# A change to a kernel

A Trainium2 kernel in raw Bass. Each change is traced through the code before it is run; then its result is given, and at the end why.

## The inputs

From the reference program:

~~~python
kernel_name = 'mk_vit_tower_d4_tok_img1024_r4_58a3f1'
~~~

The reference program's inputs, by name, type and shape:

~~~text
x: float32 [16, 3, 96, 96]
L0_tok_W: float32 [256, 768]
L0_tok_b: float32 [256]
L0_attn_A: float32 [256, 256]
L0_attn_B: float32 [256, 256]
L0_attn_C: float32 [256, 256]
L0_attn_gamma: float32 [256]
L0_attn_beta: float32 [256]
L0_ffn_rms_w: float32 [256]
L0_ffn_gate_w: float32 [8, 256]
L0_ffn_W1: float32 [8, 256, 1024]
L0_ffn_b1: float32 [8, 1024]
L0_ffn_W2: float32 [8, 1024, 256]
L0_ffn_b2: float32 [8, 256]
L1_attn_W_in: float32 [256, 512]
L1_attn_W_x: float32 [256, 288]
L1_attn_W_dt: float32 [256, 256]
L1_attn_b_dt: float32 [256]
L1_attn_A_log: float32 [256, 16]
L1_attn_D_param: float32 [256]
L1_attn_W_out: float32 [256, 256]
L1_attn_ln_g: float32 [256]
L1_attn_ln_b: float32 [256]
L1_ffn_gate_W: float32 [256, 4]
L1_ffn_gate_b: float32 [4]
L1_ffn_W1: float32 [4, 256, 256]
L1_ffn_b1: float32 [4, 256]
L1_ffn_g1: float32 [4, 256]
L1_ffn_be1: float32 [4, 256]
L1_ffn_W2: float32 [4, 256, 256]
L1_ffn_b2: float32 [4, 256]
L1_ffn_g2: float32 [4, 256]
L1_ffn_be2: float32 [4, 256]
L2_attn_w_up: float32 [1024, 256]
L2_attn_b_up: float32 [1024]
L2_attn_conv_w: float32 [512, 1, 4]
L2_attn_conv_b: float32 [512]
L2_attn_skip: float32 [512]
L2_attn_w_f: float32 [128, 4, 4]
L2_attn_w_i: float32 [128, 4, 4]
L2_attn_w_h: float32 [128, 4, 4]
L2_attn_w_down: float32 [256, 512]
L2_attn_b_down: float32 [256]
L2_ffn_gate_w: float32 [8, 256]
L2_ffn_w1: float32 [8, 256, 704]
L2_ffn_w2: float32 [8, 704, 256]
L2_ffn_w3: float32 [8, 256, 704]
L2_ffn_sw1: float32 [256, 384]
L2_ffn_sw2: float32 [384, 256]
L2_ffn_sw3: float32 [256, 384]
L3_attn_nu_log: float32 [128]
L3_attn_theta_log: float32 [128]
L3_attn_gamma_log: float32 [128]
L3_attn_B_re: float32 [128, 256]
L3_attn_B_im: float32 [128, 256]
L3_attn_C_re: float32 [256, 128]
L3_attn_C_im: float32 [256, 128]
L3_attn_D: float32 [256, 256]
L3_ffn_sg: float32 [704, 256]
L3_ffn_su: float32 [704, 256]
L3_ffn_sd: float32 [256, 704]
L3_ffn_rg: float32 [7, 704, 256]
L3_ffn_ru: float32 [7, 704, 256]
L3_ffn_rd: float32 [7, 256, 704]
L3_ffn_wr: float32 [7, 256]
L3_ffn_rb: float32 [7]
~~~

## The kernel

This version passes the check below. Parts that the changes do not touch are left out, as marked.

~~~python
from contextlib import ExitStack
import numpy as np
import concourse.bass as bass
from concourse import mybir
F32 = mybir.dt.float32
BF16 = mybir.dt.bfloat16
I32 = mybir.dt.int32
U32 = mybir.dt.uint32
ALU = mybir.AluOpType
ACT = mybir.ActivationFunctionType
AX = mybir.AxisListType
NB, L = 16, 36
T = NB * L
D = 256
KD = D // 128
TT = 128
NT = (T + TT - 1) // TT
LAST = T - TT * (NT - 1)
TILE_N = [TT] * (NT - 1) + [LAST]
PAIRS = [(0, 2), (2, 2), (4, 1)]
TH = T // 2
# ... lines 22 to 24 left out
E = 8
# ... lines 26 to 28 left out
NS = 16
# ... lines 30 to 38 left out
SB, HB = 128, 64
# ... lines 40 to 42 left out
KINDS = {"ffn0": "SSSP" + "SP" * 2 + "SSSS" + "P", "ffn2": "SSPP" + "SP" * 5 + "SP" + "P", "ffn3": "SSPP" + "SP" * 5 + "SP"}
FIXED_S = {"ffn0": 3, "ffn2": 2, "ffn3": 2}
LASTS = {"ffn0": 1, "ffn2": 1, "ffn3": 0}
NBLK = {n: len(k) for n, k in KINDS.items()}
# ... lines 47 to 51 left out
def slot_of(name, b):
# ... lines 53 to 56 left out
    at = free_blocks(name, KINDS[name][b]).index(b)
# ... lines 58 to 104 left out
def tower(nc, patches, w_tok, w_rnn, w_moe0, b2_moe0, w_in, w_x, w_dt, w_out, w_l1, be2_l1, w_up, w_gates, w_down,
# ... lines 106 to 108 left out
    with ctx:
# ... lines 110 to 112 left out
        def sem(name):
            if name not in sems:
                sems[name] = ctx.enter_context(nc.semaphore(name))
            return sems[name]
        PS = ctx.enter_context(nc.psum_tensor("PS", [128, 8, 512], F32))
# ... lines 118 to 133 left out
        H = sb("H", [TT, NT, D])
        XH = sb("XH", [TT, NT, D])
        XT = sb("XT", [128, KD, NT * TT])
        TMP = sb("TMP", [TT, NT, D])
        YT = sb("YT", [128, KD, T])
        ident = sb("ident", [128, 128])
# ... lines 140 to 154 left out
        wx_s = sb("wx_s", [128, KD, D + 2 * NS])
# ... lines 156 to 179 left out
        def part(at, *shape):
            n = int(np.prod(shape))
            assert at + n <= ARENA, (at + n, ARENA)
            names = "abcd"[:len(shape)]
            if len(shape) == 1:
                return arena[:, at:at + n]
            return arena[:, at:at + n].rearrange(f"p ({' '.join(names)}) -> p {' '.join(names)}",
                                                 **dict(zip(names, shape)))
# ... lines 188 to 201 left out
        def numbers(i):
            at = 5 * E * i
            return (tri[0:1, 5, 2 * MAXB * i:2 * MAXB * (i + 1)].rearrange("p (b v) -> p b v", v=2),
                    tri[0:1, 2, 40 + MAXB * i:40 + MAXB * (i + 1)],
                    tri[:, 6, at:at + 2 * E].rearrange("p (v e) -> p v e", v=2), tri[:, 6, at + 2 * E:at + 3 * E],
                    tri[:, 6, at + 3 * E:at + 4 * E], tri[:, 6, at + 4 * E:at + 5 * E])
        tab = {n: numbers(i) for i, n in enumerate(NBLK)}
# ... lines 209 to 224 left out
        wbuf += [part(o, WLEN), wsh]
        keep = sb("keep", [TT, 2, NT])
        patch_s = part(0, PATCH_K, T)
        wtok_s = take(PATCH_K, D)
        HN = take(KD, T)
        h_z = take(KD, 2, TT)
        assert PATCH_K * T <= WLEN
        U1 = KD * T
# ... lines 233 to 247 stand in the diff
        diagD = part(18 * U1 + T + KD * NS, KD, 128)
        n1 = part(0, NT, D)
        n1T = part(NT * D, KD, NT * TT)
        eu = part(NT * D + KD * NT * TT, 2, NT, D)
        r1, nmr1, r2, nmr2 = (sb(n, [TT, NT]) for n in ("r1", "nmr1", "r2", "nmr2"))
        U2 = KI * T
        xm = part(0, KI, T)
        zz = part(U2, KI, T)
        o2 = max(2 * U2, 2 * NT * D + KD * T + 2 * NT * D)
        wup_s = part(o2, KD, 2 * INNER)
        wg_s = part(o2 + 2 * 2 * INNER, 3, KI, 128)
        wdn_s = part(o2 + 2 * 2 * INNER + 3 * KI * 128, KI, D)
        wds_s = part(o2 + 2 * 2 * INNER + 3 * KI * 128 + KI * D, KI, D)
        o2 += 2 * 2 * INNER + 3 * KI * 128 + 2 * KI * D
        ac = part(o2, KI, T)
        df = part(o2 + U2, KI, T)
        fi = part(o2 + 2 * U2, KI, 2, T)
        def HP(m):
            return PS[:, 2 * ((m + 2) % 4):2 * ((m + 2) % 4) + 2, 0:TH]
        def GP(m, g):
            at = 4 * ((m + 1) % 2) + 2 * g
            return PS[:, at:at + 2, 0:TH]
        def SP_(m):
            return PS[:, 2 * (m % 2):2 * (m % 2) + 2, 0:TH]
        x_small = [wrnn_s[0:HB, :, :, :].rearrange("p a k d -> p (a k) d"), TMP[0:HB, :, :]]
        cosT, sinT, ncosg, cosg, sing = (sb(n, [128, L]) for n in ("cosT", "sinT", "nsinT", "cosg", "sing"))
# ... lines 274 to 276 left out
        lt = [part(i * T, T) for i in range(10)]
# ... lines 278 to 283 left out
        n_, u_, w_, x_ = 0, [0, 0], [0] * 4, [0, 0]
# ... lines 285 to 314 left out
        def seqs_of(q, b0, n_b, l0, n_l):
            w_ = PAIRS[q][1] * TILE_N[PAIRS[q][0]]
            at = L * b0 + l0 - TT * PAIRS[q][0]
# ... lines 318 to 321 left out
        def inner(x):
            return x.rearrange("p (b l) -> p b l", l=L)[:, :, 1:L]
# ... lines 324 to 326 left out
        def _(sp):
            def load(dst, src, name):
                sp.dma_start(dst, src).then_inc(sem("ld_" + name), 16)
# ... lines 330 to 346 left out
            sp.dma_start(wsh[:, 0:sum(HLEN["ffn0"])], w_moe0[0]).then_inc(sem("w3"), 16)
# ... lines 348 to 350 left out
            sp.wait_ge(sem("pool_const"), 2)
            for at in range(0, XROWS, SB):
                sp.dma_start(x_slots[at:at + SB, :], zrow[:, :]).then_inc(sem("slots_zero"), 16)
            for at in UNSENT:
                sp.dma_start(y_slots[at:at + SB, :], zrow[:, :]).then_inc(sem("slots_zero"), 16)
            def expert_blocks(name, w):
                s = STAGE[name]
                nb, at = NBLK[name], BLK0[name]
                def expert_of(b):
                    return sp.value_load(eid[0:1, bass.ds(b, 1)], min_val=0, max_val=NEXP[name] - 1)
                def load_block(b, e):
                    n_ = sum(HLEN[name])
                    src = w[bass.ds(e, 1), :, :].rearrange("e p n -> (e p) n")
                    sp.dma_start(weights_of(name, b)[:, 0:n_], src).then_inc(sem(f"w{RING[name][b % 4]}"), 16)
                def load_rows():
# ... lines 366 to 372 left out
                    for b in range(sent, nb):
                        sp.dma_start(rows_of(name, b), x_slots[slot_of(name, b):slot_of(name, b) + SB, :]).then_inc(sem("x1"), 16)
# ... lines 375 to 379 left out
                def run():
                    sp.wait_ge(sem("eid_ready"), s + 1)
                    for b in range(FIXED_S[name], 4):
                        if name == "ffn2" and b == 3:
                            sp.wait_ge(sem("scattered"), 16 * SCAT[s])
                            load_rows()
                            sp.wait_ge(sem("sdown"), 2 * CS)
                        load_block(b, expert_of(b))
                    if name != "ffn2":
                        sp.wait_ge(sem("scattered"), 16 * SCAT[s])
                        load_rows()
                    for b in range(4, sent):
                        e = expert_of(b)
                        sp.wait_ge(sem("downd"), 2 * (b - 4) + (2 * at + 2))
                        load_block(b, e)
                return begin, run
            sp.wait_ge(sem("tm_ready"), NT)
            begin, run = expert_blocks("ffn0", w_moe0)
            begin()
            sp.wait_ge(sem("bias_split"), 2)
            for i in range(3):
                sp.dma_start(bias_p[i:i + 1, :], bias_t[:, i, :]).then_inc(sem("bias_rows"), 16)
            run()
            sp.wait_ge(sem(f"row0{NT - 1}"), 16)
            sp.wait_ge(sem("downd"), 2 * BLK0["ffn2"])
            load(wl1_s, w_l1, "l1f")
            load(be2_s[:, :], be2_l1, "l1f")
            load(wsh[:, 0:SH2], w_sh2, "sh2")
            sp.wait_ge(sem("bc_rows"), 2)
# ... lines 409 to 423 stand in the diff
            load(wup_s, w_up, "l2a")
            load(wg_s, w_gates, "l2a")
            load(wdn_s, w_down, "l2a")
            sp.wait_ge(sem("tm_ready"), 6 * NT)
            begin, run = expert_blocks("ffn2", w_moe2)
            begin()
            load(wx0[:, :], w_moe2[E - 1], "last")
            run()
            sp.wait_ge(sem("downd"), 2 * BLK0["ffn3"])
            sp.wait_ge(sem(f"row1{NT - 1}"), 16)
# ... lines 434 to 436 left out
            sp.wait_ge(sem("tm_ready"), 8 * NT)
            run()
            out_v = out.rearrange("b l d -> (b l) d")
            for j in range(NT):
                sp.wait_ge(sem("out_tile"), j + 1)
                sp.dma_start(out_v[TT * j:TT * j + TILE_N[j], :], tile(H, j)).then_inc(sem("stored"), 16)
            sp.wait_ge(sem("stored"), 16 * NT)
        @block.tensor
        def _(pe):
            def mm(out_, l, r, start=True, stop=True):
                return nc.tensor.matmul(out_, l, r, start=start, stop=stop, skip_group_check=True)
# ... lines 448 to 450 left out
            def keep_warm(turns, bank=7, root=None):
                with pe.Fori(0, turns):
                    idle_products(4, bank)
                if root:
                    pe.wait_ge(sem("var_ready"), root)
                    idle_products(5, bank)
            def transpose_x(name):
                s = SUB[name]
                for j in range(NT):
                    pe.wait_ge(sem("xh_ready"), NT * s + j + 1)
                    n_ = TILE_N[j]
                    for d in range(KD):
                        at = PAIRS[j // 2][1] * n_ * d + TT * (j % 2)
# ... lines 464 to 484 left out
            def routed(name):
                at, nb = BLK0[name], NBLK[name]
# ... lines 487 to 505 left out
                def up(b, p, x, kind):
# ... lines 507 to 510 left out
                    if x == 0:
                        pe.wait_ge(sem("xbT"), b + (at + 1))
# ... lines 513 to 530 left out
                def down(b, p, x, kind):
                    pe.wait_ge(sem("hid2"), 2 * b + (2 * at + x + 1))
                    if x == 0:
                        pe.wait_ge(sem("y_sb"), b + (at + 1))
# ... lines 535 to 546 left out
                def joined(b, p, first):
                    pe.wait_ge(sem("y_sb"), b + (at + 1 + 2))
# ... lines 549 to 651 left out
            def tsl(j):
                return slice(TT * j, TT * j + TILE_N[j])
# ... lines 654 to 681 left out
            def rnn_step(t):
                def product(m, k, width=TT // 2):
                    at = NB * (t // 2)
# ... lines 685 to 706 left out
            pe.wait_ge(sem("rnn_kept"), L)
            token_products("attn0", lambda k, j: HN[:, k, tsl(j)], KD, lambda k: wrnn_s[:, 2, k, :])
            def combined_weights():
# ... lines 710 to 716 left out
                for q in range(KD):
                    for m in range(KD):
                        last = mm(PS[:, 1, D * q:D * (q + 1)], wx_s[:, m, 128 * q:128 * (q + 1)], winT[:, m, :], m == 0, m == KD - 1)
                last.then_inc(sem("wc_psum"), 1)
                for k in range(KD):
                    for m in range(KD):
                        last = mm(PS[:, 2, 2 * NS * k:2 * NS * (k + 1)], winT[:, m, 128 * k:128 * (k + 1)],
                                  wx_s[:, m, D:D + 2 * NS], m == 0, m == KD - 1)
                last.then_inc(sem("wc_psum"), 1)
                pe.wait_ge(sem("wc_copied"), 2)
                for k in range(KD):
                    for q in range(KD):
                        last = mm(PS[:, 3, D * k:D * (k + 1)], wx_s[:, q, 128 * k:128 * (k + 1)], wdt_s[:, q, :], q == 0, q == KD - 1)
                last.then_inc(sem("wc_psum"), 1)
            combined_weights()
            keep_warm(6, root=4)
# ... lines 733 to 736 left out
            keep_warm(2)
            ranks("ffn0")
            keep_warm(3)
            routed("ffn0")
            keep_warm(4, 3, root=5)
            transpose_x("attn1")
            pe.wait_ge(sem("xt_ready"), 3 * SUB["attn1"] + 3)
            def from_xt(outs, w_of, done):
                for h in range(2):
                    for k in range(KD):
                        last = mm(outs[h], w_of(k), XT[:, k, hsl(h)], k == 0, k == KD - 1)
                last.then_inc(sem(done), 1)
            for m in range(KD):
                from_xt([PS[:, 4 + 2 * m + h, 0:TH] for h in range(2)], lambda k: wdt_s[:, k, 128 * m:128 * (m + 1)], "dt_psum")
            from_xt([PS[0:2 * NS, h, 0:TH] for h in range(2)], lambda k: wx_s[:, k, D:D + 2 * NS], "bc_psum")
            for m in range(2 * KD):
# ... lines 753 to 772 stand in the diff
            keep_warm(12, root=7)
            transpose_x("ffn1")
            gate_logits("ffn1")
            def bias_of(bank, q, i):
                j, n = PAIRS[q]
                b_ = bias_p[:, None, i * D:(i + 1) * D].to_broadcast([128, n, D])
                mm(PS[:, bank, 0:n * D].rearrange("p (j d) -> p j d", d=D), ones_b[:, :], b_, True, False)
            def first_products(e):
                for q in range(len(PAIRS)):
# ... lines 782 to 784 left out
                for q, (j0, n) in enumerate(PAIRS):
                    for j in range(j0, j0 + n):
                        z = PS[:, q, (j % 2) * D:(j % 2 + 1) * D]
                        for k in range(KD):
                            last = mm(z, XT[:, k, TT * j:TT * (j + 1)], wl1_s[:, 0, e, k, :], False, k == KD - 1)
                    last.then_inc(sem("e1_z1"), 1)
            def n1_transposes(e):
                for q, (j0, n) in enumerate(PAIRS):
# ... lines 793 to 796 left out
                    for d in range(KD):
                        for j in range(j0, j0 + n):
                            n_ = TILE_N[j]
                            at = n * n_ * d + TT * (j % 2)
                            last = nc.tensor.transpose(PS[:, 3 + 4 * (i % 2), at:at + n_],
                                                       n1[0:n_, j, 128 * d:128 * (d + 1)], ident[0:n_, 0:n_])
                    last.then_inc(sem("e1_t"), 1)
            def second_products(e):
                for q in range(len(PAIRS)):
# ... lines 806 to 808 left out
                for q, (j0, n) in enumerate(PAIRS):
# ... lines 810 to 815 left out
            def second_shifts():
# ... lines 817 to 822 left out
                for j in range(NT):
                    mm(TM(j), combT[:, tsl(j)], be2_s[:, :]).then_inc(sem("tm_ready"), 1)
# ... lines 825 to 909 left out
            for j in range(NT):
# ... lines 911 to 916 left out
                mm(TM(j), lt[9][:, tsl(j)], wlru_s[:, 3, :], False, True).then_inc(sem("tm_ready"), 1)
# ... lines 918 to 926 left out
        def _(act):
# ... lines 928 to 955 left out
            def gate_exp(name):
                g = GATES[name]
                act.wait_ge(sem("gate_shifted"), g + 1)
                nc.scalar.activation(ge[:, :, :], gl[:, :, :], ACT.Exp).then_inc(sem("gate_exp"), 1)
            def place_copies(name, b, bank):
# ... lines 961 to 964 left out
                nc.scalar.activation(placeT[i][:, 4 * TT:T], PS[:, bank + 2 if name == "ffn0" else bank + 1, 0:T - 4 * TT],
                                     ACT.Copy).then_inc(sem("placeT"), 1)
            def routed(name):
                at, nb = BLK0[name], NBLK[name]
                two_in = name != "ffn0"
                def x_copy(b, p, kind):
                    act.wait_ge(sem("xt_t"), b + (at + 1))
# ... lines 972 to 975 left out
                    else:
                        for d in range(KD):
                            last = nc.scalar.activation(xbT[p][:, d, 0:n_], PS[:, 7 - p, SB * d:SB * d + n_], ACT.Copy,
                                                        scale=col("rms_w", d))
                        last.then_inc(sem("xbT"), 1)
                def silu(b, p, x, kind):
                    act.wait_ge(sem("upd"), 2 * b + (2 * at + x + 1))
# ... lines 983 to 992 left out
                def y_copy(b, hb, p, kind):
                    act.wait_ge(sem("downd"), 2 * b + (2 * at + 2))
# ... lines 995 to 1002 left out
                def y_store(b, p, kind):
                    act.wait_ge(sem("y_sb"), b + (at + 1 + 2))
                    if b >= nb - LASTS[name]:
                        act.sem_inc(sem(f"y{p}"), 16)
# ... lines 1007 to 1044 left out
            nc.scalar.activation(lru_c[:, 0:1], col("nu"), ACT.Exp).then_inc(sem("lru_a"), 1)
            nc.scalar.activation(lru_c[:, 2:3], col("theta"), ACT.Exp).then_inc(sem("lru_a"), 1)
            nc.scalar.activation(lru_c[:, 3:4], col("gamma"), ACT.Exp).then_inc(sem("lru_a"), 1)
            act.wait_ge(sem("lru_a"), 3)
            nc.scalar.activation(lru_c[:, 1:2], lru_c[:, 0:1], ACT.Exp, scale=-1.0).then_inc(sem("lru_a"), 1)
# ... lines 1050 to 1065 left out
            nc.scalar.activation(winT, PS[:, 0, :].rearrange("p (m i) -> p m i", m=KD), ACT.Copy).then_inc(sem("wc_copied"), 1)
            square_root()
            act.wait_ge(sem("wc_psum"), 3)
            nc.scalar.activation(wx_s[:, :, 0:D], PS[:, 1, :].rearrange("p (q i) -> p q i", q=KD), ACT.Copy)\
                .then_inc(sem("wc_copied"), 1)
            nc.scalar.activation(wx_s[:, :, D:D + 2 * NS], PS[:, 2, 0:KD * 2 * NS].rearrange("p (k c) -> p k c", k=KD), ACT.Copy)\
                .then_inc(sem("wc_copied"), 1)
            act.wait_ge(sem("wc_psum"), 4)
            nc.scalar.activation(wdt_s[:, :, :], PS[:, 3, :].rearrange("p (k f) -> p k f", k=KD), ACT.Copy)\
# ... lines 1075 to 1077 left out
            act.sem_inc(sem("y_sb"), 2)
            act.sem_inc(sem("y0"), 16)
            act.sem_inc(sem("y1"), 16)
            routed("ffn0")
            xt_copy("attn1")
            nc.scalar.activation(A_s[:, :, :], colv[:, COL["A_log"]:COL["A_log"] + KD * NS]
                                 .rearrange("p (k n) -> p k n", k=KD), ACT.Exp).then_inc(sem("A_exp"), 1)
            for m in range(KD):
                act.wait_ge(sem("dt_psum"), m + 1)
                nc.scalar.activation(hs_[:, 1, m].rearrange("p (h t) -> p h t", h=2), PS[:, 4 + 2 * m:6 + 2 * m, 0:TH], ACT.Abs,
                                     bias=col("b_dt", m)).then_inc(sem("dt_abs"), 1)
                act.wait_ge(sem("dt_abs"), m + 1)
                nc.scalar.activation(hs_[:, 0, m], hs_[:, 1, m], ACT.Exp, scale=-1.0).then_inc(sem("dt_e"), 1)
            act.wait_ge(sem("bc_psum"), 1)
            for h in range(2):
                nc.scalar.activation(bc_s[0:2 * NS, TH * h:TH * (h + 1)], PS[0:2 * NS, h, 0:TH], ACT.Copy)\
                    .then_inc(sem("bc_rows"), 1)
            def xz_copy(m):
                act.wait_ge(sem("xz_psum"), m + 1)
                dst = xs[:, m, :] if m < 2 else zs[:, m - 2, :]
# ... lines 1098 to 1118 stand in the diff
            act.wait_ge(sem("combT_psum"), GATES["ffn1"] + 1)
            nc.scalar.activation(combT[0:E, 0:3 * TT], PS[0:E, 3, 0:3 * TT], ACT.Copy)
            nc.scalar.activation(combT[0:E, 3 * TT:T], PS[0:E, 7, 0:T - 3 * TT], ACT.Copy).then_inc(sem("combT_ready"), 1)
            for e in range(E1 + 1):
                if e < E1:
                    square_root()
                    act.wait_ge(sem("e1_r1"), e + 1)
                    for j in range(NT):
                        if e:
                            act.wait_ge(sem("e1_t"), 3 * e)
                        n_ = TILE_N[j]
                        ins = nc.scalar.activation(n1[0:n_, j, :], PS[0:n_, j // 2, (j % 2) * D:(j % 2 + 1) * D],
                                                   ACT.Identity, bias=nmr1[0:n_, j:j + 1], scale=r1[0:n_, j:j + 1])
                        if j % 2 or j == NT - 1:
                            ins.then_inc(sem("e1_n1"), 1)
                    for q, (j, n) in enumerate(PAIRS):
                        i = 3 * e + q
                        w_ = n * TILE_N[j]
# ... lines 1137 to 1139 left out
                        for d in range(KD):
                            last = nc.scalar.activation(n1T[:, d, TT * j:TT * j + w_],
                                                        PS[:, 3 + 4 * (i % 2), w_ * d:w_ * (d + 1)], ACT.Relu,
                                                        bias=col("be1", e * KD + d), scale=col("g1", e * KD + d))
                        last.then_inc(sem("e1_h"), 1)
                if e:
# ... lines 1146 to 1148 left out
                    for j in range(NT):
                        if f >= 2:
                            act.wait_ge(sem("e1_add"), 3 * (f - 2) + j // 2 + 1)
                        n_ = TILE_N[j]
                        ins = nc.scalar.activation(eu[0:n_, f % 2, j, :], PS[0:n_, 4 + j // 2, (j % 2) * D:(j % 2 + 1) * D],
                                                   ACT.Identity, bias=nmr2[0:n_, j:j + 1], scale=r2[0:n_, j:j + 1])
                        if j % 2 or j == NT - 1:
                            ins.then_inc(sem("e1_u"), 1)
# ... lines 1157 to 1170 left out
            def hidden_copy(m):
                act.wait_ge(sem("h_psum"), m + 1)
                nc.scalar.activation(two(df[:, m, :]), HP(m), ACT.Copy).then_inc(sem("hidden_act"), 1)
# ... lines 1174 to 1189 left out
            for m in range(KI):
# ... lines 1191 to 1194 left out
                nc.scalar.activation(fi[:, m], fi[:, m], ACT.Exp, scale=-1.0).then_inc(sem("g_exp"), 1)
                act.wait_ge(sem("g_exp"), m + 1)
                nc.scalar.activation(fi[:, m], fi[:, m], ACT.Ln, bias=1.0).then_inc(sem("g_ln"), 1)
            nc.scalar.preload_act_table(ACT.Sigmoid)
            act.wait_ge(sem("gates_read"), KI)
            for m in range(KI):
# ... lines 1201 to 1205 left out
                for g, sign in ((0, 1.0), (1, -1.0)):
                    nc.scalar.activation(fi[:, m, g], xm[:, m, :], ACT.Sigmoid, scale=sign).then_inc(sem("sig"), 1)
# ... lines 1208 to 1219 left out
        def _(pool):
# ... lines 1221 to 1230 left out
            def step(ins, n):
                ins.then_inc(sem("bias_step"), 1)
# ... lines 1233 to 1237 left out
            def dispatch(name, choices):
# ... lines 1239 to 1242 left out
                for k in range(choices):
                    for j in range(NT):
                        pool.indirect_dma_start(x_slots, bass.IndirectOffsetOnAxis(ap=posu[0:TILE_N[j], k, j:j + 1], axis=0),
                                                tile(XH, j), None).then_inc(sem("scattered"), 16)
            def collect(name, choices):
# ... lines 1248 to 1250 left out
                    pool.wait_ge(sem(f"y{p}"), 16 * (last + 1))
                for j in range(NT):
                    if name == "ffn3" and j:
                        pool.wait_ge(sem("ssilu"), SHN["ffn3"] + CH2 + j + 1)
                    for k in range(choices):
                        pool.indirect_dma_start(Yg[0:TILE_N[j], k, j * D:(j + 1) * D], None, y_slots[0:SLOTS[name], :],
                                                bass.IndirectOffsetOnAxis(ap=posu[0:TILE_N[j], k, j:j + 1], axis=0))\
                            .then_inc(sem(f"row{k}{j}"), 16)
# ... lines 1259 to 1272 stand in the diff
                    u = pair(eu[:, e % 2], q)
                    nc.gpsimd.tensor_tensor(u, u, row("g2", D, e)[0:TILE_N[j], None, :].to_broadcast([TILE_N[j], n, D]), ALU.mult)\
                        .then_inc(sem("e1_ug"), 1)
            for m in range(KI):
                pool.wait_ge(sem("g_ln"), m + 1)
                nc.gpsimd.tensor_tensor(fi[:, m, 0], fi[:, m, 0], fi[:, m, 1], ALU.subtract).then_inc(sem("ln_diff"), 1)
                pool.wait_ge(sem("gates_psum"), m + 1)
                pool.wait_ge(sem("z_read"), m + 1)
# ... lines 1281 to 1286 left out
        def _(dve):
            v = nc.vector
            chain = [0]
            def link(ins):
                chain[0] += 1
                ins.then_inc(sem("dve_step"), 1)
                dve.wait_ge(sem("dve_step"), chain[0])
            def mark(ins):
                chain[0] += 1
                ins.then_inc(sem("dve_step"), 1)
            def join():
                dve.wait_ge(sem("dve_step"), chain[0])
# ... lines 1299 to 1330 left out
            def gates(name, second, over_chosen, bias=None):
# ... lines 1332 to 1352 left out
                if second:
                    ins = v.tensor_tensor(mks[:, :, :], msk[:, 0], msk[:, 1], ALU.add)
                else:
                    ins = v.tensor_copy(mks[:, :, :], msk[:, 0])
                if name in STAGE:
                    ins.then_inc(sem("masks"), 1)
# ... lines 1359 to 1371 left out
            def placed_rows(name, i):
# ... lines 1373 to 1377 left out
                for j in range(NT):
                    ins = v.tensor_scalar(one_hot[i - n][0:TILE_N[j], j, :], tri[0:TILE_N[j], 4, :],
# ... lines 1380 to 1383 left out
                    else:
                        ins.then_inc(sem("one_hot"), 1)
# ... lines 1386 to 1397 left out
            def chosen_rows(name, b):
                at_ = HB * (b % 2)
                for j in range(NT):
                    ins = v.tensor_scalar(one_hot[b // 2][0:TILE_N[j], j, at_:at_ + HB], tri[0:TILE_N[j], 4, 0:HB], cnt[0:TILE_N[j], b, j:j + 1],
# ... lines 1402 to 1404 left out
                    else:
                        ins.then_inc(sem("one_hot"), 1)
# ... lines 1407 to 1476 left out
            def side_tiles(tm0, n, tiles=range(NT)):
                for j in tiles:
# ... lines 1479 to 1482 left out
                    ins = v.tensor_tensor(tile(H, j), tile(H, j), TM(j), ALU.add)
                    if j < tiles[-1]:
                        mark(ins)
                    else:
                        ins.then_inc(sem("side_added"), 1)
# ... lines 1488 to 1504 left out
            def routed(name):
                at, nb = BLK0[name], NBLK[name]
                part_chunk = HU[name][1] // 128 * SB
                link(v.memset(hid_b[1][64:128, part_chunk:3 * SB], 0.0))
                def emit(b, hb, p, kind, before, after):
                    n_ = SB if kind == "P" else HB
                    for x in range(2):
                        dve.wait_ge(sem("silu2"), 2 * b + (2 * at + x + 1 - 2 * NBLK["ffn0"]))
                        full = HU[name][x] // 128 * SB
                        ins = v.tensor_tensor(firsts(hid_b[x][:, 0:full], n_), firsts(sg_s[x][:, 0:full], n_),
                                              firsts(PS[:, 2 * x + 1, 0:full], n_), ALU.mult)
                        if full < 3 * SB:
                            ins = v.tensor_tensor(hid_b[x][0:64, full:full + n_], sg_s[x][0:64, full:full + n_],
                                                  PS[64:128, 2 * x, full:full + n_], ALU.mult)
                        ins.then_inc(sem("hid2"), 1)
# ... lines 1520 to 1525 left out
            def collect(name, choices, uses):
                for j in range(NT - 1):
                    collect_tile(name, j, choices, uses)
                for q, (j, n) in enumerate(PAIRS):
# ... lines 1530 to 1535 left out
                    ins = v.tensor_tensor(pair(H, q), pair(H, q),
                                          PS[0:TILE_N[j], (4, 6, 7)[q], 0:n * D].rearrange("p (j d) -> p j d", d=D), ALU.add)
                    if name == "ffn0" and n == 1:
                        ins.then_inc(sem("side_added"), 1)
# ... lines 1540 to 1550 left out
            dve.sem_inc(sem("xt_pad"), 1)
# ... lines 1552 to 1594 left out
            dve.sem_inc(sem("xt_ready"), 1)
            dve.sem_inc(sem("h_zero"), 1)
# ... lines 1597 to 1629 left out
            while n < L - 1:
                w = min(n, L - 1 - n)
# ... lines 1632 to 1645 left out
            link(v.memset(lam[:, :].rearrange("p (b l) -> p b l", l=L)[:, :, 0:1], 0.0))
            link(v.tensor_scalar(lam[:, :], lam[:, :], c_(1), None, ALU.mult))
            collect("ffn0", 1, (1, 0))
            def residual(tm0):
                for q in range(len(PAIRS)):
                    tile_in(tm0, 2 * q)
                    link(v.tensor_tensor(pair(H, q), pair(H, q), TM2(q), ALU.add))
                    for j in range(PAIRS[q][0], PAIRS[q][0] + PAIRS[q][1]):
                        tile_stats(tile(H, j), j)
            layer_norm_h()
            for d in range(KD):
                last = v.tensor_scalar(diagD[:, d, :], ident[:, :], col("D_param", d), None, ALU.mult)
# ... lines 1658 to 1664 stand in the diff
                                col("b_dt", m), 0.0, ALU.add, ALU.max).then_inc(sem("dt_relu"), 1)
                dve.wait_ge(sem("dt_e"), m + 1)
                v.tensor_scalar(u[:, m], ee[:, m], 1.0, None, ALU.add).then_inc(sem("dt_u"), 1)
                dve.wait_ge(sem("dt_u"), m + 1)
                link(v.scalar_tensor_tensor(ee[:, m], u[:, m], 1.0, ee[:, m], ALU.subtract, ALU.subtract))
                dve.wait_ge(sem("dt_relu"), m + 1)
# ... lines 1671 to 1713 stand in the diff
            y_tail = PS[:, 2, 0:KD * (T - Y_CUT)].rearrange("p (k t) -> p k t", k=KD)
            v.tensor_tensor(ys[:, :, Y_CUT:T], y_tail, zs[:, :, Y_CUT:T], ALU.mult).then_inc(sem("ys_ready"), 1)
            normed_residual(3 * NT, "ln_g", "ln_b")
            layer_norm_h()
            v.memset(n1T[:, :, T:NT * TT], 0.0).then_inc(sem("n1_pad"), 1)
            gates("ffn1", True, True, "gate_b1")
            def add_pairs(e, stats_too=False):
                for q, (j0, n) in enumerate(PAIRS):
                    dve.wait_ge(sem("e1_ug"), 3 * e + q + 1)
# ... lines 1723 to 1728 left out
            def product_norm(ready, e, bank, scale, shift, done, weight=None):
                for j in range(NT):
                    dve.wait_ge(sem(ready), 3 * e + j // 2 + 1)
                    mark(v.bn_stats(tile(stats, j), PS[0:TILE_N[j], bank + j // 2, (j % 2) * D:(j % 2 + 1) * D]))
# ... lines 1733 to 1736 left out
                rsqrt(scale[:, :], mv[:, :, 1], LN_EPS)
                if weight is not None:
                    link(v.tensor_tensor(scale[:, :], scale[:, :], weight, ALU.mult))
                v.scalar_tensor_tensor(shift[:, :], mv[:, :, 0], -1.0, scale[:, :], ALU.mult, ALU.mult)\
# ... lines 1741 to 1743 left out
            for e in range(E1 + 1):
                if e < E1:
                    product_norm("e1_z1", e, 0, r1, nmr1, "e1_r1")
                if e == 0:
                    for q in range(len(PAIRS)):
# ... lines 1749 to 1766 left out
            for m in range(KI):
                dve.wait_ge(sem("x_read"), m + 1)
                link(v.tensor_scalar(df[:, m, :], xm[:, m, :], col("conv_w", 4 * m + 3), col("conv_b", m), ALU.mult, ALU.add))
                for back in range(1, 4):
                    xv = xm[:, m, :].rearrange("p (b l) -> p b l", l=L)[:, :, 0:L - back]
                    dv = df[:, m, :].rearrange("p (b l) -> p b l", l=L)[:, :, back:L]
                    ins = v.scalar_tensor_tensor(dv, xv, col("conv_w", 4 * m + 3 - back), dv, ALU.mult, ALU.add)
                    if back < 3:
                        link(ins)
                    else:
                        ins.then_inc(sem("conv_ready"), 1)
# ... lines 1778 to 1798 left out
            for m in range(KI):
# ... lines 1800 to 1809 left out
                v.tensor_tensor(df[:, m, :].rearrange("p (b l) -> p b l", l=L), zz[:, m, :].rearrange("p (b l) -> p b l", l=L),
                                xv[:, :, L - 1:L].to_broadcast([128, NB, L]), ALU.mult).then_inc(sem("h2_ready"), 1)
# ... lines 1812 to 1873 left out
            dve.sem_inc(sem("out_tile"), 3)
# ... lines 1875 to 1877 left out
def kernel(**inputs):
# ... lines 1879 to 1976 left out
    bc_scratch = nc.dram_tensor("bc_scratch", (2 * NS, T), F32, kind="Internal").ap()
# ... lines 1978 to 1982 left out
~~~

## The check

Each version is built for the chip and then run in the instruction-level simulator with its race detector on. The run must end, and the outputs must be finite and agree with the reference within bounds. A version can fail by a data race, a semaphore race, a deadlock, NaN or inf, wrong values, a read of memory that it has not written, or a refusal by the build. The simulator fills memory that was never written with NaN and refuses most reads of bytes that still belong to an earlier tile.

## Change 1, to the kernel above

~~~diff
--- before.py
+++ after.py
@@ -233,15 +233,18 @@
         xs, zs, dr, dl, dx, ys = (part(i * U1, KD, T) for i in range(6))
         winT = YT[:, :, 0:D]
         def XZ_PS(m):
-            return (PS[:, 0:2] if m else PS[:, 2:4])[:, :, 0:TH]
-        dA = [PS[:, 3 + 2 * d:5 + 2 * d, :].rearrange("p b c -> p (b c)")[:, 0:T] for d in range(KD)]
+            return (PS[:, 0:2] if m % 2 else PS[:, 2:4])[:, :, 0:TH]
+        XB = [PS[:, 4 + 2 * d:6 + 2 * d, :].rearrange("p b c -> p (b c)")[:, 0:T] for d in range(KD)]
         Y_CUT = 512
         Y_PARTS = [(0, slice(0, Y_CUT), PS[:, 0, 0:Y_CUT]), (1, slice(0, Y_CUT), PS[:, 1, 0:Y_CUT]),
                    (0, slice(Y_CUT, T), PS[:, 2, 0:T - Y_CUT]), (1, slice(Y_CUT, T), PS[:, 2, T - Y_CUT:2 * (T - Y_CUT)])]
-        dBx = part(8 * U1, 2, KD, T)
+        dA = part(8 * U1, 2, KD, T)
         hs_ = part(10 * U1, 2, KD, T)
         hC = part(12 * U1, 2, KD, T)
-        bcB = part(14 * U1, 4, T)
+        diagB = part(14 * U1, 2, NT, 128)
+        BT = part(14 * U1 + 2 * NT * 128, NT, NS)
+        dxT = [part(2 * U1 + D * j, D) if j < 4 else part(14 * U1 + 2 * NT * 128 + NT * NS, D) for j in range(NT)]
+        C_CUT, C_CUT_LAST = 480, 160
         bcC = part(16 * U1, 4, T)
         bc_s = part(18 * U1, T)
         A_s = part(18 * U1 + T, KD, NS)
@@ -409,15 +412,11 @@
             sp.dma_start(bc_scratch, bc_s[0:2 * NS, :]).then_inc(sem("bc_stored"), 16)
             sp.wait_ge(sem("bc_stored"), 16)
             for n in range(4):
-                sp.dma_start(bcB[:, n], bc_scratch[n:n + 1, :].to_broadcast([128, T])).then_inc(sem(f"B{n}"), 16)
                 sp.dma_start(bcC[:, n], bc_scratch[NS + n:NS + n + 1, :].to_broadcast([128, T]))\
                     .then_inc(sem(f"C{n}"), 16)
             with sp.Fori(1, NS // 4) as i:
                 for n in range(4):
-                    sp.wait_ge(sem("dbx_done"), 4 * i + (n - 3))
-                    sp.dma_start(bcB[:, n], bc_scratch[bass.ds(4 * i + n, 1), :].to_broadcast([128, T]))\
-                        .then_inc(sem(f"B{n}"), 16)
-                    sp.wait_ge(sem("hc_done"), 4 * i + (n - 1))
+                    sp.wait_ge(sem("hc_read"), 4 * i + (n - 1))
                     sp.dma_start(bcC[:, n], bc_scratch[bass.ds(4 * i + (NS + n), 1), :].to_broadcast([128, T]))\
                         .then_inc(sem(f"C{n}"), 16)
             sp.wait_ge(sem("tm_ready"), 4 * NT)
@@ -753,20 +752,54 @@
                 if m == 1:
                     pe.wait_ge(sem("bc_rows"), 2)
                 if m >= 2:
-                    pe.wait_ge(sem("xz_read"), m)
+                    pe.wait_ge(sem("xz_read"), m - 1)
                 from_xt([XZ_PS(m)[:, h, :] for h in range(2)], lambda k: win_s[:, k, 128 * m:128 * (m + 1)], "xz_psum")
+                if m == 1:
+                    pe.wait_ge(sem("dt_relu"), 1)
+                    pe.wait_ge(sem("dt_abs"), 1)
+                    for j in range(NT):
+                        for k in range(KD):
+                            last = mm(PS[:, 4, NS * j:NS * (j + 1)], XT[:, k, TT * j:TT * (j + 1)], wx_s[:, k, D:D + NS],
+                                      k == 0, k == KD - 1)
+                    last.then_inc(sem("dxt_psum"), 1)
+            pe.wait_ge(sem("dx_ready"), 2)
+            for j in range(NT):
+                for d in range(KD):
+                    at = D * (j % 2) + 128 * d
+                    last = nc.tensor.transpose(PS[0:TILE_N[j], 5 + j // 2, at:at + 128], dx[:, d, tsl(j)], ident[:, :])
+                if j % 2 or j == NT - 1:
+                    last.then_inc(sem("dxt_psum"), 1)
+            def state_input(n, d, p):
+                pe.wait_ge(sem("scan_half"), 2 * n + (d + 1))
+                for j in range(NT):
+                    last = mm(XB[d][:, tsl(j)], dxT[j][0:TILE_N[j], 128 * d:128 * (d + 1)], diagB[0:TILE_N[j], p, j, 0:TILE_N[j]])
+                last.then_inc(sem("xb"), 1)
+            def state_output(n, p):
+                pe.wait_ge(sem("hc_done"), n + 3)
+                pe.wait_ge(sem("hc_dve"), n + 1)
+                for d, ts, acc in Y_PARTS:
+                    last = mm(acc, ident[:, :], hC[:, p, d, ts], False, False)
+                last.then_inc(sem("hc_read"), 1)
+            pe.wait_ge(sem("dx_ready"), KD + 3)
+            pe.wait_ge(sem("diag_b"), 2)
+            for d in range(KD):
+                state_input(0, d, 0)
+            pe.wait_ge(sem("diag_b"), 3)
+            state_input(1, 0, 1)
             pe.wait_ge(sem("xz_read"), 4)
             pe.wait_ge(sem("diag_ready"), 1)
             for i, (d, ts, acc) in enumerate(Y_PARTS):
                 mm(acc, diagD[:, d, :], xs[:, d, ts], i < 3, False)
             pe.sem_inc(sem("hc_read"), 2)
-            keep_warm(3)
-            with pe.Fori(0, NS // 2) as i:
-                for n in range(2):
-                    pe.wait_ge(sem("hc_done"), 2 * i + (n + 3))
-                    for d, ts, acc in Y_PARTS:
-                        last = mm(acc, ident[:, :], hC[:, n, d, ts], False, False)
-                    last.then_inc(sem("hc_read"), 1)
+            state_input(1, 1, 1)
+            with pe.Fori(0, NS // 2 - 1) as i:
+                for p in range(2):
+                    pe.wait_ge(sem("diag_b"), 2 * i + (p + 4))
+                    for d in range(KD):
+                        state_input(2 * i + (p + 2), d, p)
+                    state_output(2 * i + p, p)
+            for p in range(2):
+                state_output(NS - 2 + p, p)
             idle_products(7)
             pe.wait_ge(sem("ys_ready"), 1)
             token_products("attn1", lambda k, j: ys[:, k, tsl(j)], KD, lambda k: wout_s[:, k, :])
@@ -1098,21 +1131,37 @@
                 nc.scalar.activation(dst.rearrange("p (h t) -> p h t", h=2), XZ_PS(m), ACT.Copy).then_inc(sem("xz_read"), 1)
             for m in range(KD):
                 act.wait_ge(sem("dt_u"), m + 1)
-                nc.scalar.activation(dBx[:, 1, m], dBx[:, 0, m], ACT.Ln).then_inc(sem("dt_ln"), 1)
+                nc.scalar.activation(dA[:, 1, m], dA[:, 0, m], ACT.Ln).then_inc(sem("dt_ln"), 1)
                 xz_copy(m)
+            act.wait_ge(sem("dxt_psum"), 1)
+            nc.scalar.activation(BT[:, :, :], PS[:, 4, 0:NT * NS].rearrange("p (j n) -> p j n", n=NS), ACT.Copy)\
+                .then_inc(sem("diag_b"), 1)
+            act.wait_ge(sem("diag_b"), 1)
+            def state_diagonal(n, p):
+                for j in range(NT):
+                    n_ = TILE_N[j]
+                    last = nc.scalar.activation(diagB[0:n_, p, j, 0:n_], ident[0:n_, 0:n_], ACT.Copy, scale=BT[0:n_, j, bass.ds(n, 1)])
+                last.then_inc(sem("diag_b"), 1)
+            def decay(n, d, p):
+                nc.scalar.activation(inner(dA[:, p, d]), inner(dl[:, d, :]), ACT.Exp, scale=A_s[:, d, bass.ds(n, 1)])\
+                    .then_inc(sem("dA_ready"), 1)
+            state_diagonal(0, 0)
             act.wait_ge(sem("A_ready"), 1)
-            act.wait_ge(sem("dA_zero"), KD)
-            def decays(n):
-                for d in range(KD):
-                    act.wait_ge(sem("scan_half"), 2 * n + (d + 1))
-                    act.wait_ge(sem("delta_ready"), d + 1)
-                    nc.scalar.activation(inner(dA[d]), inner(dl[:, d, :]), ACT.Exp, scale=A_s[:, d, bass.ds(n, 1)])\
-                        .then_inc(sem("dA_ready"), 1)
-            decays(0)
+            act.wait_ge(sem("delta_ready"), KD + 1)
+            for d in range(KD):
+                decay(0, d, 0)
             for m in range(KD, 2 * KD):
                 xz_copy(m)
-            with act.Fori(1, NS) as n:
-                decays(n)
+            state_diagonal(1, 1)
+            for d in range(KD):
+                decay(1, d, 1)
+            with act.Fori(0, NS // 2 - 1) as i:
+                for p in range(2):
+                    act.wait_ge(sem("xb"), 4 * i + (2 * p + 2))
+                    state_diagonal(2 * i + (p + 2), p)
+                    for d in range(KD):
+                        act.wait_ge(sem("scan_half"), 4 * i + (2 * p + d + 3))
+                        decay(2 * i + (p + 2), d, p)
             nc.scalar.activation(zs[:, :, :], zs[:, :, :], ACT.Silu).then_inc(sem("z_silu"), 1)
             xt_copy("ffn1", norms=2)
             gate_exp("ffn1")
@@ -1259,14 +1308,18 @@
             dispatch("ffn0", 1)
             collect("ffn0", 1)
             pool.sem_inc(sem("hc_done"), 2)
-            with pool.Fori(0, NS // 4) as i:
+            def weigh(i, n, to):
+                pool.wait_ge(sem("scan_half"), 8 * i + (2 * n + 4))
+                pool.wait_ge(sem("hc_read"), 4 * i + (n + 1))
+                pool.wait_ge(sem(f"C{n}"), 16 * i + 16)
+                nc.gpsimd.tensor_tensor(hC[:, n % 2, :, 0:to], hs_[:, n % 2, :, 0:to],
+                                        bcC[:, n:n + 1, 0:to].to_broadcast([128, KD, to]), ALU.mult)\
+                    .then_inc(sem("hc_done"), 1)
+            with pool.Fori(0, NS // 4 - 1) as i:
                 for n in range(4):
-                    pool.wait_ge(sem("scan_half"), 8 * i + (2 * n + 4))
-                    pool.wait_ge(sem("hc_read"), 4 * i + (n + 1))
-                    pool.wait_ge(sem(f"C{n}"), 16 * i + 16)
-                    nc.gpsimd.tensor_tensor(hC[:, n % 2, :, :], hs_[:, n % 2, :, :],
-                                            bcC[:, n:n + 1, :].to_broadcast([128, KD, T]), ALU.mult)\
-                        .then_inc(sem("hc_done"), 1)
+                    weigh(i, n, C_CUT)
+            for n in range(4):
+                weigh(NS // 4 - 1, n, C_CUT if n < 3 else C_CUT_LAST)
             for e in range(E1):
                 for q, (j, n) in enumerate(PAIRS):
                     pool.wait_ge(sem("e1_u"), 3 * e + q + 1)
@@ -1658,7 +1711,7 @@
                 mark(last)
             join()
             dve.sem_inc(sem("diag_ready"), 1)
-            ee, u, ln_u = hs_[:, 0], dBx[:, 0], dBx[:, 1]
+            ee, u, ln_u = hs_[:, 0], dA[:, 0], dA[:, 1]
             for m in range(KD):
                 dve.wait_ge(sem("dt_abs"), m + 1)
                 v.tensor_scalar(dr[:, m, :].rearrange("p (h t) -> p h t", h=2), PS[:, 4 + 2 * m:6 + 2 * m, 0:TH],
@@ -1671,43 +1724,45 @@
                 mark(v.tensor_tensor(dl[:, m], dr[:, m], ee[:, m], ALU.subtract))
             dve.wait_ge(sem("A_exp"), 1)
             v.tensor_scalar(A_s[:, :, :], A_s[:, :, :], -1.0, None, ALU.mult).then_inc(sem("A_ready"), 1)
-            dve.wait_ge(sem("xz_read"), 1)
-            for d in range(KD):
-                v.memset(dA[d].rearrange("p (b l) -> p b l", l=L)[:, :, 0:1], 0.0).then_inc(sem("dA_zero"), 1)
             for m in range(KD):
                 dve.wait_ge(sem("dt_ln"), m + 1)
                 link(v.scalar_tensor_tensor(ln_u[:, m], u[:, m], 1.0, ln_u[:, m], ALU.is_gt, ALU.mult))
                 v.tensor_tensor(dl[:, m], dl[:, m], ln_u[:, m], ALU.add).then_inc(sem("delta_ready"), 1)
-                if m == 0:
-                    dve.sem_inc(sem("scan_half"), 2)
+            dve.wait_ge(sem("delta_ready"), KD)
+            v.memset(dA[:, :, :, :].rearrange("p s k (b l) -> p (s k b) l", l=L)[:, :, 0:1], 0.0).then_inc(sem("delta_ready"), 1)
+            dve.sem_inc(sem("scan_half"), 2)
             for m in range(KD):
                 dve.wait_ge(sem("delta_ready"), m + 1)
                 dve.wait_ge(sem("xz_read"), m + 1)
-                mark(v.tensor_tensor(dx[:, m], dl[:, m], xs[:, m], ALU.mult))
-            join()
-            def input_of(i, n):
-                dve.wait_ge(sem(f"B{n}"), 16 * i + 16)
-                if not (isinstance(i, int) and 8 * i + 2 * n == 0):
-                    dve.wait_ge(sem("scan_half"), 8 * i + 2 * n)
-                v.tensor_tensor(dBx[:, n % 2, :, :], dx[:, :, :], bcB[:, n:n + 1, :].to_broadcast([128, KD, T]), ALU.mult)\
-                    .then_inc(sem("dbx_done"), 1)
+                v.tensor_tensor(dx[:, m], dl[:, m], xs[:, m], ALU.mult).then_inc(sem("dx_ready"), 1)
+            for q, (j, n) in enumerate(PAIRS):
+                dve.wait_ge(sem("dxt_psum"), q + 2)
+                for i in range(j, j + n):
+                    ins = v.tensor_copy(dxT[i][0:TILE_N[i], :], PS[0:TILE_N[i], 5 + q, D * (i - j):D * (i - j + 1)])
+                    if i < j + n - 1:
+                        mark(ins)
+                    else:
+                        ins.then_inc(sem("dx_ready"), 1)
             def scan(i, n):
-                dve.wait_ge(sem("dbx_done"), 4 * i + (n + 1))
                 dve.wait_ge(sem("hc_done"), 4 * i + (n + 1))
                 for d in range(KD):
+                    dve.wait_ge(sem("xb"), 8 * i + (2 * n + d + 1))
                     dve.wait_ge(sem("dA_ready"), 8 * i + (2 * n + d + 1))
-                    v.tensor_tensor_scan(hs_[:, n % 2, d], dA[d], dBx[:, n % 2, d], 0.0, ALU.mult, ALU.add)\
+                    v.tensor_tensor_scan(hs_[:, n % 2, d], dA[:, n % 2, d], XB[d], 0.0, ALU.mult, ALU.add)\
                         .then_inc(sem("scan_half"), 1)
-            dve.wait_ge(sem("dA_zero"), KD)
-            input_of(0, 0)
+            def weigh(i, n, at):
+                dve.wait_ge(sem("scan_half"), 8 * i + (2 * n + 4))
+                dve.wait_ge(sem("hc_read"), 4 * i + (n + 1))
+                dve.wait_ge(sem(f"C{n}"), 16 * i + 16)
+                v.tensor_tensor(hC[:, n % 2, :, at:T], hs_[:, n % 2, :, at:T], bcC[:, n:n + 1, at:T].to_broadcast([128, KD, T - at]),
+                                ALU.mult).then_inc(sem("hc_dve"), 1)
             with dve.Fori(0, NS // 4 - 1) as i:
                 for n in range(4):
-                    input_of(i + (n + 1) // 4, (n + 1) % 4)
                     scan(i, n)
+                    weigh(i, n, C_CUT)
             for n in range(4):
-                if n < 3:
-                    input_of(NS // 4 - 1, n + 1)
                 scan(NS // 4 - 1, n)
+                weigh(NS // 4 - 1, n, C_CUT if n < 3 else C_CUT_LAST)
             dve.wait_ge(sem("z_silu"), 1)
             dve.wait_ge(sem("hc_read"), NS + 2)
             link(v.tensor_tensor(ys[:, :, 0:Y_CUT], PS[:, 0:2, 0:Y_CUT], zs[:, :, 0:Y_CUT], ALU.mult))
~~~

### Trace

1. Hunks in order.
- Layout: `XZ_PS` alternates banks 2:4 and 0:2. `dA` moves to SBUF at 8*U1. `XB[0]` is banks 4-5 and `XB[1]` banks 6-7. `bcB` gives way to `diagB`, `BT` and `dxT[4]`; `dxT[0..3]` lie at 2*U1, inside `dr`.
- SP: B broadcasts go; C refills wait on `hc_read`.
- PE: the B product, dx transposes, `state_input`, `state_output`.
- ACT: `BT` copy, `state_diagonal`, `decay` into two slots.
- Pool: `weigh` covers columns 0:to.
- DVE: `dA` memset, dx, `dxT` copies, scans from `XB`, `weigh` for at:T.

2. Addresses. U1 = 2*576 = 1152. `dA` is 9216..11520 and `hs_` starts at 11520. `diagB` has 2*5*128 = 1280 words, 16128..17408. `BT` ends at 17488 and `dxT[4]` at 17744; `bcC` starts at 18432. `dxT[0..3]` is 2304..3328, inside `dr` (2304..3456). Is `dr` dead by then? Its last read is the marked `dl = dr - ee`. The later `link(...)` on `ln_u` waits for the whole chain before any `dxT` copy, so it is.

3. xz banks. m=0 writes 2:4. m=1 writes 0:2 after `bc_rows` 2, when the rows in banks 0 and 1 have been copied. m=2 reuses 2:4 after `xz_read` 1, and m=3 reuses 0:2 after `xz_read` 2. Waiting for m-1 is the right count for two slots.

4. B product in bank 4. Old readers are the Abs and relu of m=0, covered by `dt_abs` 1 and `dt_relu` 1. Tile 4 reads XT columns 512..640. XT has NT*TT = 640 columns, and an `xt_pad` signal precedes. The pad write is left out, but the unchanged `first_products` reads the same span. Each j finishes its k pair before the next start clears the bank's bits. ACT waits `dxt_psum` 1, writes `BT`, and waits `diag_b` 1 before using it.

5. Transposes: banks 5, 6, 7. `dx_ready` 2 implies dt_ln 2, hence dt_u 2, dt_e 2, both Abs reads and both relu reads. `dxt_psum` becomes 2, 3, 4 after j=1, 3, 4; DVE waits q+2 = 2, 3, 4. Tile 4 uses 64 output partitions and 256 columns, as its copy reads. DVE gives `dx_ready` 2+3 = 5, and PE waits KD+3 = 5 before `XB` overwrites banks 5-7. Bank 4 is free by `diag_b` 2. The first copy of each pair is only marked, but the VectorE queue is strict FIFO, so the second's increment covers it.

6. Arithmetic of `state_input`. lhsT is [tokens, 128 channels], rhs is [tokens, tokens] with B on the diagonal; the output is dx times B by channel and token. K=64 for tile 4, whose output is columns 512..576, the start of the next bank. No matmul crosses a bank. Start clears only bits, and nothing accumulates in these banks, so neighbouring tiles' data survive (the Trainium skill's PSUM page).

7. XB reuse. `scan_half` starts at 2, so scan (n,d) brings it to 2n+d+3. `state_input(n,d)` waits 2n+d+1, which is scan (n-1,d) finished. n=0: 1 and 2; n=1: 3 and 4; n=15: 31 and 32. Scan waits `xb` 2n+d+1: 1, 2, ..., 32. The scan takes SBUF `dA` and a single PSUM input, which is legal; the read spans two banks, which the Trainium skill's advanced details page allows.

8. dA slots. `u` and `ln_u` use them first. The memset waits `delta_ready` 2 and raises it to 3; ACT waits 3 before decay 0. Decays write only columns 1..35 of each sequence, so the zero column persists in both slots. The loop decay for n=2i+p+2 waits 4i+2p+d+3 = 2(n-2)+d+3, scan (n-2,d) finished. i=0,p=0,d=0: 3; i=6,p=1,d=1: 30. Both match.

9. diagB slots. Overwriting for n waits `xb` 4i+2p+2, both inputs of n-2. `diag_b` after diagonal n is n+2; PE waits 2, 3, then 2i+p+4 = n+2. At n=15 that is 17. `BT[0:n_, j, bass.ds(n, 1)]` is a per-partition scale, as `A_s` was, and Copy with a tensor scale is legal.

10. Start-up cycle? PE holds `hc_read` +2 behind `state_input(1,0,1)`, which needs scan_half 3. DVE's scan 0 needs `hc_done` 1, xb 1 and 2, dA_ready 1 and 2; none needs hc_read. ACT issues decays 0, xz copies 2 and 3, then diagonal 1, giving `diag_b` 3 and xz_read 4. So PE reaches the increment and `weigh(0)` proceeds. Steady state: input n+2 needs scan n+1, which follows DVE weigh n, needing hc_read n+1 from output n-2, already issued. Scan n+1 needs Pool weigh n-1, which needs output n-3. No cycle. Trips: PE inputs 0..15, outputs 0..13 then 14, 15; DVE and Pool 12+4.

11. hC and hs_. Pool writes 0:480 and DVE 480:576; for n=15 the split is 160 on both sides. Both writers wait hc_read n+1, output n-2 done; PE waits `hc_done` n+3 and `hc_dve` n+1. Can scan n overwrite `hs_` while DVE weigh n-2 reads it? Pool's half is covered by hc_done n+1. DVE's half: weigh n-1 waits `scan_half` 2n+2, the completion of scan n-1, queued behind weigh n-2 in a FIFO. That closes it. The scan-to-weigh read has its own wait on scan_half.

12. bcC refill for state 4i+n waits hc_read 4i+n-1; output k leaves k+3, so k = 4i+n-4, the slot's former state, and that output waited for both readers. DVE and Pool both wait 16i+16, and the next refill cannot start before both have passed.

13. Y banks 0-2: first products wait `xz_read` 4. The second piece of bank 2 omits start and meets cleared bits. No later start hits these banks in the loop. `keep_warm(3)`, whose default bank is 7, is removed. `idle_products(7)` comes after output 15, which waits `hc_dve` 16, after the last scan, so even bank 7 is free.

14. Tail. `zs` Silu: ACT's scan_half waits up to 30 pass through hc_read and PE's xz_read 4, ordering the copies. The `n1T` pad memset touches 2496..2560, inside `dxT[0]`; the last `xb` waits ended those reads. No wait on `B{n}`, `dbx_done` or `dA_zero` remains in the printed lines.

15. Weighing: every slot count agrees and no cycle appears. The riskiest new access is PE refilling `XB[d]` under the scan, closed by `pe.wait_ge(sem("scan_half"), 2 * n + (d + 1))`. Left-out helpers leave some doubt. The forecast is a pass.

Verdict before the run: it passes the check (chance of passing: 87 in 100).

### Result

The version passed the check. It also gave the right result on a Trainium2 chip.

## Why change 1 passed

A near version failed with a data race:

~~~text
PsumBankConflict: PSUM bank conflict (core 0): PE WRITE(PS) and the earlier Activation READ(PS) both use PSUM bank 0, partitions 0-31, and nothing orders them: the earlier instruction is Activation instruction #280 and engine PE is only synchronized with Activation instructions through #278.
Prior Instruction I-5379 : ACT Activation wait:S[xz_psum]>=2 out=[dt.float32@arena_set+576:[[22500, 128], [1, 576]]] in=[dt.float32@PS_set:[[4096, 128], [512, 2], [1, 288]], 0, 1, 0] func=ActivationFunctionType.Copy  update:S[xz_read]++1
[cut]
~~~

From that version to this one:

~~~diff
--- before.py
+++ after.py
@@ -234,5 +234,5 @@
         winT = YT[:, :, 0:D]
         def XZ_PS(m):
-            return (PS[:, 0:2] if m else PS[:, 2:4])[:, :, 0:TH]
+            return (PS[:, 0:2] if m % 2 else PS[:, 2:4])[:, :, 0:TH]
         XB = [PS[:, 4 + 2 * d:6 + 2 * d, :].rearrange("p b c -> p (b c)")[:, 0:T] for d in range(KD)]
         Y_CUT = 512
@@ -417,6 +417,5 @@
             with sp.Fori(1, NS // 4) as i:
                 for n in range(4):
-                    sp.wait_ge(sem("hc_done"), 4 * i + (n - 1))
-                    sp.wait_ge(sem("hc_dve"), 4 * i + (n - 3))
+                    sp.wait_ge(sem("hc_read"), 4 * i + (n - 1))
                     sp.dma_start(bcC[:, n], bc_scratch[bass.ds(4 * i + (NS + n), 1), :].to_broadcast([128, T]))\
                         .then_inc(sem(f"C{n}"), 16)
@@ -1730,5 +1729,5 @@
                 link(v.scalar_tensor_tensor(ln_u[:, m], u[:, m], 1.0, ln_u[:, m], ALU.is_gt, ALU.mult))
                 v.tensor_tensor(dl[:, m], dl[:, m], ln_u[:, m], ALU.add).then_inc(sem("delta_ready"), 1)
-            join()
+            dve.wait_ge(sem("delta_ready"), KD)
             v.memset(dA[:, :, :, :].rearrange("p s k (b l) -> p (s k b) l", l=L)[:, :, 0:1], 0.0).then_inc(sem("delta_ready"), 1)
             dve.sem_inc(sem("scan_half"), 2)
~~~

The tightest new wait is `pe.wait_ge(sem("xz_read"), m - 1)`. `xz_copy(m)` raises `xz_read` to m+1, so the wait proves only that the copy of product m-2 has finished. That is enough only if products m and m-1 use different banks, which `if m % 2` ensures: products 0 and 2 take banks 2-3, products 1 and 3 take banks 0-1.

The near version kept `if m`, so products 1, 2 and 3 all took banks 0-1. Product 2 waited for `xz_read` 1, the copy of product 0, while `xz_copy(1)` could still be reading bank 0. The message names that reader: it waits `S[xz_psum]>=2` and writes at arena word 576, which is `xs[:, 1]`. The PE write's own line is cut, so product 2 as the writer is likely. The kernel before the change also had `if m`, but waited for `xz_read` m, which covered the copy of m-1.

The deciding rule is in the message and the PSUM page alike: two engines' accesses to one bank and quadrant must be ordered, reads included.

The other large risk is `XB[d]` refilled under a scan. `pe.wait_ge(sem("scan_half"), 2 * n + (d + 1))` is met exactly when scan (n-1, d) ends. No run without that wait is shown: not run.

The trace in hindsight. The forecast was right. Step 3 decided it for the place where the near version broke: "m=2 reuses 2:4 after `xz_read` 1, and m=3 reuses 0:2 after `xz_read` 2", the right count for two alternating slots.

Step 14 gave only the upper half of the `n1T` pad; the other half, words 1856..1920, lies in `zs`, whose last printed read precedes the memset on DVE.

Step 4 rested on the left-out XT pad write, and step 13 on left-out `idle_products`. For these inputs the pass settles both in the simulator; the correct chip result is separate evidence. Step 15 ranked the `XB` refill as riskiest and did not weigh the xz wait there.

To carry over. When a wait before reusing PSUM is relaxed by one count, list the banks each iteration writes and confirm that the copy still outstanding reads a different bank.
